# A change to a kernel

A Trainium2 kernel in raw Bass. Each change is traced through the code before it is run; then its result is given, and at the end why.

## The inputs

From the reference program:

~~~python
kernel_name = 'mk_sandwich_d2_jaxref_r8_29ce76'
~~~

The reference program's inputs, by name, type and shape:

~~~text
L0_attn_x: float32 [2, 2048, 128]
L0_attn_Wxproj: float32 [96, 128]
L0_attn_Wdt: float32 [1, 64]
L0_attn_bdt: float32 [1]
L0_attn_Wxs: float32 [16, 128]
L0_attn_A_log: float32 [1, 16]
L0_attn_Wout: float32 [128, 16]
L0_attn_Dp: float32 [128]
L0_ffn_Wg: float32 [8, 128]
L0_ffn_W1: float32 [8, 256, 128]
L0_ffn_W2: float32 [8, 128, 256]
L0_ffn_W3: float32 [8, 256, 128]
L1_attn_gamma: float32 [128]
L1_attn_w_q: float32 [128, 128]
L1_attn_w_kv: float32 [128, 256]
L1_attn_w_out: float32 [128, 128]
L1_ffn_Wg: float32 [8, 128, 512]
L1_ffn_Wu: float32 [8, 128, 512]
L1_ffn_Wd: float32 [8, 512, 128]
L1_ffn_Wr: float32 [128, 8]
~~~

## The kernel

This version passes the check below. Parts that the changes do not touch are left out, as marked.

~~~python
from contextlib import ExitStack
import numpy as np
import concourse.bass as bass
from concourse import mybir
from concourse.bass import ds
F32 = mybir.dt.float32
U32 = mybir.dt.uint32
I32 = mybir.dt.int32
BF16 = mybir.dt.bfloat16
ALU = mybir.AluOpType
ACT = mybir.ActivationFunctionType
AX = mybir.AxisListType
P = 128
NB, L, D = 2, 2048, 128
T = NB * L // P
TB = T // NB
CH = 4
J = TB // CH
W = J * P
NS = 16
E0, CAP, H0 = 8, NB * L // 8, 256
EPS = 1e-5
SEG = NB * L // 16
HD, DH = 8, 16
KW = 24
GR = NB * CH
HALF = DH // 2
VW = HD * (DH + 1)
NR = 1 + HALF + DH
NF = P + NR
KF = NF + HALF
HEAD_AT = ((0, 2, 1, 3), (5, 7, 4, 6))
ROUND = ((0, 2, 4, 6), (1, 3, 5, 7))
NKV = P + HD * KW
E1, H1 = 8, 512
NT = 2 * NB * L // P + E1 - 1
ROUNDS = 15
LEAD = 1
ROWS = D + E0
class Tally:
    def __init__(self, eng, sem):
        self.eng, self.sem, self.base, self.i, self.per, self.k = eng, sem, 0, 0, 0, 0
    def begin(self, i, per):
        self.i, self.per, self.k = i, per, 0
    def end(self, trips):
        assert self.k == self.per or trips == 1, (self.k, self.per)
        self.base += trips * self.k
        self.i, self.per, self.k = 0, 0, 0
    def mark(self, ins):
        ins.then_inc(self.sem, 1)
        self.k += 1
        return self.k
    def wait(self, k=None):
        self.eng.wait_ge(self.sem, LEAD + self.i * self.per + (self.base + (self.k if k is None else k)))
def program(nc, inp, outs):
    with ExitStack() as ctx:
        def sb(name, shape, dt=F32):
            return ctx.enter_context(nc.sbuf_tensor(name, shape, dt))
        leading = []
        def sem(name):
            leading.append(ctx.enter_context(nc.semaphore(name)))
            return leading[-1]
        def sw_sem(name):
            return ctx.enter_context(nc.semaphore(name))
        bank = [ctx.enter_context(nc.psum_tensor(f"bank{i}", [P, 512], F32)) for i in range(8)]
        x1row_dram = nc.dram_tensor("x1row_dram", [T * P, ROWS], F32, kind="Internal").ap()
        score_dram = nc.dram_tensor("score_dram", [E0, T * P], F32, kind="Internal").ap()
        list_dram = nc.dram_tensor("list_dram", [E0 * CAP], I32, kind="Internal").ap()
        sum_dram = nc.dram_tensor("sum_dram", [T * P, D], F32, kind="Internal").ap()
        x3row_dram = nc.dram_tensor("x3row_dram", [T * P, D], F32, kind="Internal").ap()
        y_dram = nc.dram_tensor("y_dram", [2 * T * P + NT * P, D], F32, kind="Internal").ap()
        CON = ("wa", "wxp", "wdt", "bdt", "alog", "wout", "dp", "ident", "wg0")
        LATER = ("blk", "tri", "bits", "low_bit", "iota", "pcol", "tile128", "emask", "wqkv", "gamma", "wo", "wr",
                 "sums_of", "pairs_of", "one_row", "form_main", "form_rest", "form_pair", "form_one", "mask_head", "tri128", "iota_t", "slot_pad", "choice128", "rev8")
        X = sb("X", [P, NB, CH, W])
# ... lines 76 to 79 left out
        def part(at, n, dt=F32):
            v = arena[:, at:at + n]
            return v if dt == F32 else v.bitcast(dt)
        arena2 = sb("arena2", [P, 2848])
        def small(at, n):
            return arena2[:, at:at + n]
# ... lines 86 to 134 left out
        met = sb("met", [P, 4])
# ... lines 136 to 275 left out
        f_xtps = sem("f_xt_in_psum")
        f_xt = sem("f_xt")
        f_gate = sem("f_gate_product")
        f_silu = sem("f_silu")
        f_gated = sem("f_gated")
        f_gtps = sem("f_gated_t_in_psum")
        f_gt = sem("f_gated_t")
        f_y = sem("f_y")
        f_yr = sem("f_y_copied")
        f_st = [sw_sem(f"f_rows_stored_{q}") for q in range(4)]
        f_up = sem("f_up_product")
        g_y = [sem(f"g_results_loaded_{u}") for u in range(2)]
        g_first = sem("g_first_weighted")
        g_sum = sem("g_sum")
        g_nmr = sem("g_shift")
        g_yn = sem("g_normalised")
        g_var = sem("g_var")
        g_rstd = sem("g_rstd")
        g_out = sem("g_out")
        f_weights = sem("f_weight_exp")
        d_scaled = sem("d_weights_scaled")
        c_zst = sw_sem("c_sums_cleared")
        c_srch = sem("c_search_loaded")
        c_cnt = sem("c_count")
        c_tot = sem("c_total")
        c_post = sem("c_post_counts")
        c_postps = sem("c_post_sums")
        c_q = sem("c_slots")
        c_abps = sem("c_slots_by_token")
        c_hot = sem("c_one_hots_compared")
        c_valp = sem("c_places_by_slot")
        c_one = sem("c_one_hots")
        c_lps = sem("c_list_in_psum")
        c_lst = sem("c_list")
        c_lstst = sem("c_list_stored")
        c_idx = sem("c_idx_loaded")
        c_mx = sem("c_max")
        c_mxps = sem("c_max_in_psum")
        c_ex = sem("c_exp")
        c_xg = [sw_sem(f"rows_gathered_{k}") for k in range(4)]
        f_x, F_X = c_xg, 16 * E0
        c_xtps = sem("c_xt_in_psum")
        c_xt = sem("c_xt")
        c_h = sem("c_h")
        c_sg = sem("c_silu")
        c_gg = sem("c_gated")
        c_gtps = sem("c_gt_in_psum")
        c_gt = sem("c_gt")
        c_y = sem("c_y")
        c_wk = sem("c_slot_weight")
        c_wtok = sem("c_token_weights")
        c_wst = sem("c_token_weights_stored")
        c_yw = sem("c_yw")
        c_acc = [sw_sem(f"c_added_{k}") for k in range(4)]
        s_pch = sem("pool_chain")
        s_w1 = sem("ffn1_weights")
        s_w0 = sem("ffn0_weights")
        s_const = sem("const_loaded")
        s_alog = sem("alog_loaded")
        s_x = [sem(f"x_loaded_{c}") for c in range(CH)]
        s_later = sem("later_constants_loaded")
        s_fill = sem("constants_filled")
        s_dvech = sem("dve_chain")
        s_actch = sem("act_chain")
        s_wdt = sem("wdt_product")
        s_wa = sem("wa_ready")
        s_ea = sem("exp_alog")
        a_var = sem("a_var")
        a_rstd = sem("a_rstd")
        a_xnmr = sem("a_shift")
        a_xn = sem("a_xn")
        a_xt_ps = sem("a_xt_in_psum")
        a_xt = sem("a_xt")
        a_proj = sem("a_proj")
        a_lz = sem("a_softplus_parts")
        a_dt = sem("a_dt")
        a_bar = sem("a_bar")
        a_hc = sem("a_hc")
        a_y = sem("a_y")
        a_yvar = sem("a_y_var")
        a_yrstd = sem("a_y_rstd")
        a_ynmr = sem("a_y_shift")
        a_yn = sem("a_yn")
        a_x1var = sem("a_x1_var")
        a_x1rstd = sem("a_x1_rstd")
        a_x1n = sem("a_x1n")
        a_x1t_ps = sem("a_x1t_in_psum")
        a_x1t = sem("a_x1t")
        a_st_ps = sem("a_score_rows_in_psum")
        a_st = sem("a_score_rows")
        a_rowst = sem("a_rows_stored")
        a_scst = sem("a_scores_stored")
        s_out = sem("out_stored")
        def chunks(step):
            for c in range(-2, CH):
                step(c)
        def at_least(eng, signal, n):
            if n > 0:
                eng.wait_ge(signal, LEAD + n)
        def early(g, n):
            return isinstance(g.n, int) and g.n < n
        class Tile:
            def __init__(self, i, k):
                self.n, self.lap, self.ring, self.pair = 4 * i + k, i + k // 4, k % 4, k % 2
        def pipeline(eng, count, step, lead, lag, chain=None, per=0):
            def alone(s):
                if chain:
                    chain.begin(0, 0)
                step(lambda d: Tile(0, s + d) if 0 <= s + d < count else None)
                if chain:
                    chain.end(1)
            for s in range(-lead, 8):
                alone(s)
            trips = (count - 4) // 4 - 2
            with eng.Fori(0, trips) as i:
                if chain:
                    chain.begin(i, 4 * per)
                for k in range(8, 12):
                    step(lambda d: Tile(i, k + d))
                if chain:
                    chain.end(trips)
            for s in range(8 + 4 * trips, count + lag):
                alone(s)
        QKV = (1, 2, 5, 6)
        RISE = (0, 1, 2, 5)
        QUARTERS = [(c, slice(h * T // 2, (h + 1) * T // 2)) for c in range(2) for h in range(2)]
        class Group:
            def __init__(self, i, k):
                self.n, self.b, self.trip = 2 * i + k, k % 2, i + k // 2
                self.place = CH * self.b + self.trip
        def groups(eng, step, lead, lag, first, chain=None, per=0):
            def alone(s):
                if chain:
                    chain.begin(0, 0)
                step(lambda d: Group(0, s + d) if 0 <= s + d < GR else None)
                if chain:
                    chain.end(1)
            last = first + (GR - lead - first) // 2 * 2
            for s in range(-lead, first):
                alone(s)
            with eng.Fori(0, (last - first) // 2) as i:
                if chain:
                    chain.begin(i, 2 * per)
                for k in range(first, first + 2):
                    step(lambda d: Group(i, k + d))
                if chain:
                    chain.end((last - first) // 2)
            for s in range(last, GR + lag):
                alone(s)
        def each_group(step, lag):
            for s in range(GR + lag):
                step(lambda d: Group(0, s + d) if 0 <= s + d < GR else None)
        block = ctx.enter_context(nc.Block())
        x_d = inp["x"].rearrange("(b c j p) d -> c p b j d", b=NB, c=CH, j=J, p=P)
        row_d = x1row_dram.rearrange("(b c j p) d -> c b p j d", b=NB, c=CH, j=J, p=P)
        sum_d = sum_dram.rearrange("(b c j p) d -> c p b j d", b=NB, c=CH, j=J, p=P)
        sc_d = score_dram.rearrange("e (b c w) -> c e b w", b=NB, c=CH)
        Xv = X[:, :, :, :].rearrange("p b c (j d) -> p c b j d", j=J)
        @block.sync
        def _(sp):
            tiles = dict(wqkv=wqkv, gamma=gamma, wo=wo, wr=wr, mask_head=mask_head, sums_of=sums_of, pairs_of=pairs_of,
                         one_row=one_row, form_main=form_main, form_rest=form_rest, form_pair=form_pair, form_one=form_one,
                         tri128=tri128, iota_t=iota_t,
                         slot_pad=slot_pad, choice128=choice128, rev8=rev8, blk=blk, tri=tri, bits=bits, low_bit=low_bit,
                         iota=iota, pcol=pcol, tile128=tile128, emask=emask)
            for c in range(CH):
                for b in range(NB):
                    sp.dma_start(Xv[:, c, b], x_d[c, :, b]).then_inc(s_x[c], 16)
            for name in LATER:
                sp.dma_start(tiles[name][:], inp[name]).then_inc(s_later, 16)
            with sp.Fori(0, CH) as c:
                for b in range(NB):
                    sp.wait_ge(a_x1n, LEAD + c * 2 + b + 1)
                    sp.dma_start(row_d[ds(c, 1), b, :, :, 0:D].rearrange("o p j d -> (o p) j d"),
                                 row[:, b]).then_inc(a_rowst, 16)
                sp.wait_ge(a_st, LEAD + c * 2 + 2)
                sp.dma_start(sc_d[ds(c, 1)].rearrange("o e b w -> (o e) b w"), sT[:]).then_inc(a_scst, 16)
            sp.wait_ge(a_rowst, LEAD + 32 * CH)
            sp.wait_ge(a_scst, LEAD + 16 * CH)
            sp.dma_start(srch[:], score_dram.rearrange("e (s w) -> (e s) w", w=SEG)).then_inc(c_srch, 16)
            sp.dma_start(wgu[:], inp["wgu"]).then_inc(s_w1, 16)
            sp.dma_start(w13[:], inp["w13"]).then_inc(s_w0, 16)
            sp.dma_start(w2[:], inp["w2"]).then_inc(s_w0, 16)
            sp.wait_ge(c_wtok, LEAD + 1)
            sp.dma_start(x1row_dram.rearrange("(t p) d -> p t d", p=P)[:, :, D:ROWS], wtok[:]).then_inc(c_wst, 16)
            sp.wait_ge(c_lst, LEAD + 1)
            sp.dma_start(list_dram.rearrange("(p b) -> p b", b=32), lsti[:]).then_inc(c_lstst, 16)
            sp.wait_ge(c_lstst, LEAD + 16)
            sp.dma_start(idx[:], list_dram.rearrange("(e q k) -> q e k", e=E0, k=4)).then_inc(c_idx, 16)
            for k in range(4):
                sp.wait_ge(c_acc[k], 16 * E0)
            sum_l = sum_dram.rearrange("(g j p) d -> g p j d", j=J, p=P)
            def load_sums(at):
                g = at(0)
                if g:
                    if not early(g, 2):
                        sp.wait_ge(d_x2, LEAD + g.n - 1)
                    sp.dma_start(acc[:, g.b], sum_l[ds(g.place, 1)].rearrange("o p j d -> (o p) j d")).then_inc(d_acc[g.b], 16)
                    if early(g, 2) and g.b:
                        sp.dma_start(wd, inp["wd"]).then_inc(s_w1, 16)
            groups(sp, load_sums, 0, 0, 2)
            row3_d = x3row_dram.rearrange("(g j p) d -> g p j d", j=J, p=P)
            def store_rows(at):
                g = at(0)
                if g:
                    sp.wait_ge(q_row, LEAD + g.n + 1)
                    sp.dma_start(row3_d[ds(g.place, 1)].rearrange("o p j d -> (o p) j d"),
                                 row[:, g.b]).then_inc(q_rowst[g.b], 16)
            groups(sp, store_rows, 0, 0, 0)
            for q in range(4):
                sp.wait_ge(f_st[q], 16 * ((NT - q + 3) // 4))
            y_l = y_dram[0:2 * T * P, :].rearrange("(c g j p) d -> g p c j d", c=2, j=J, p=P)
            out_l = outs[0].rearrange("(g j p) d -> g p j d", j=J, p=P)
            x_l = X[:].rearrange("p b c (j d) -> p (b c) j d", j=J)
            def results(at):
                g, l = at(2), at(-1)
                if g:
                    if not early(g, 2):
                        sp.wait_ge(g_sum, LEAD + g.n - 1)
                    for c in range(2):
                        sp.dma_start(fin[:, g.b, c], y_l[ds(g.place, 1), :, c].rearrange("o p j d -> (o p) j d")).then_inc(
                            g_y[g.b], 16)
                if l:
                    sp.wait_ge(g_out, LEAD + l.n + 1)
                    sp.dma_start(out_l[ds(l.place, 1)].rearrange("o p j d -> (o p) j d"),
                                 x_l[:, ds(l.place, 1)].rearrange("p o j d -> p (o j) d")).then_inc(s_out, 16)
            groups(sp, results, 2, 1, 2)
            sp.wait_ge(s_out, LEAD + 16 * NB * CH)
        @block.gpsimd
        def _(pool):
            nc.gpsimd.memset(mhalf[:], -0.5)
            nc.gpsimd.memset(ones[:], 1.0)
            nc.gpsimd.memset(carry[:], 0.0).then_inc(s_fill, 1)
            pool.wait_ge(s_fill, LEAD + 1)
            nc.gpsimd.memset(onesW[:], 1.0)
            nc.gpsimd.memset(zero[:], 0.0).then_inc(s_fill, 1)
            pool.wait_ge(s_fill, LEAD + 2)
            def factors(c):
                for b in range(NB):
                    if c + 2 < CH:
                        pool.wait_ge(a_var, LEAD + (c + 2) * 2 + b + 1)
                        nc.gpsimd.tensor_tensor(rstdx[:, b], vex[:, b], mhalf[:, 0:J], ALU.pow).then_inc(a_rstd, 1)
                for var, done in ((a_yvar, a_yrstd), (a_x1var, a_x1rstd)):
                    for b in range(NB):
                        if c >= 0:
                            pool.wait_ge(var, LEAD + c * 2 + b + 1)
                            nc.gpsimd.tensor_tensor(rstd[:, b], ve[:, b], mhalf[:, 0:J], ALU.pow).then_inc(done, 1)
            chunks(factors)
            for t in range(T // 4):
                pool.dma_start(sum_dram.rearrange("(t k p) d -> t p k d", p=P, k=4)[t], zero[:]).then_inc(c_zst, 16)
            pool.wait_ge(c_idx, LEAD + 16)
            pool.wait_ge(c_zst, 16 * T // 4)
            pc = Tally(pool, s_pch)
            def pool_gate(n):
                pc.wait()
                pc.mark(nc.gpsimd.tensor_tensor(pgate[:, n:n + 1], ones[:, 0:1], ones[:, 0:1], ALU.add))
            pool.wait_ge(c_wst, LEAD + 16)
            def route0(at):
                n = at(3)
                if n:
                    if early(n, 4):
                        pc.wait()
                        pc.mark(nc.gpsimd.tensor_copy(gcur[:, n.ring:n.ring + 1],
                                                      idx[:, ds(n.lap, 1), n.ring:n.ring + 1].rearrange("p o k -> p (o k)")))
                    else:
                        pool.wait_ge(c_xtps, LEAD + n.n - 3)
                        pool.wait_ge(c_wk, LEAD + n.n - 3)
                    pool_gate(0)
                    nc.gpsimd.indirect_dma_start(xg[:, n.ring], None, x1row_dram,
                                                 bass.IndirectOffsetOnAxis(ap=gcur[:, n.ring:n.ring + 1].bitcast(U32), axis=0)
                                                 ).then_inc(c_xg[n.ring], 16)
                o = at(-3)
                if o:
                    if o.ring == 0 and not early(o, 4):
                        for k in range(4):
                            pool.wait_ge(c_acc[k], 16 * o.lap)
                    pool.wait_ge(c_yw, LEAD + o.n + 1)
                    pool_gate(1)
                    nc.gpsimd.indirect_dma_start(sum_dram, bass.IndirectOffsetOnAxis(ap=scur[:, o.ring:o.ring + 1].bitcast(U32),
                                                                                     axis=0),
                                                 yw[:, o.ring], None, compute_op=ALU.add).then_inc(c_acc[o.ring], 16)
            pipeline(pool, T, route0, 3, 3, pc, 2)
            def power(u, wait, n, done, count=J):
                pool.wait_ge(wait, LEAD + n)
                nc.gpsimd.tensor_tensor(rstd[:, u], ve[:, u], mhalf[:, 0:J], ALU.pow).then_inc(done, 1)
            def key_pass(at):
                g = at(1)
                if g:
                    if not early(g, 2):
                        pool.wait_ge(d_xn, LEAD + g.n - 1)
                    power(g.b, d_fvar, g.n + 1, d_frstd)
                    power(g.b, d_xvar, g.n + 1, d_xrstd)
            groups(pool, key_pass, 1, 0, 2)
            def query_pass(at):
                k = at(-2)
                if k:
                    if not early(k, 2):
                        pool.wait_ge(q_row, LEAD + k.n - 1)
                    power(k.b, q_yvar, k.n + 1, q_yrstd)
                    power(k.b, q_xvar, k.n + 1, q_xrstd)
            each_group(query_pass, 2)
            pool.wait_ge(r_lists, LEAD + 2)
            for u in range(2):
                pool.wait_ge(q_rowst[u], LEAD + 16 * CH)
            def route(at):
                n = at(3)
                if n:
                    if not early(n, 4):
                        pool.wait_ge(f_xtps, LEAD + n.n - 3)
                    pc.wait()
                    pc.mark(nc.gpsimd.tensor_copy(gcur[:, n.ring:n.ring + 1], gidx1[:, ds(n.n, 1)]))
                    pool_gate(0)
                    nc.gpsimd.indirect_dma_start(xr[:, n.ring], None, x3row_dram,
                                                 bass.IndirectOffsetOnAxis(ap=gcur[:, n.ring:n.ring + 1].bitcast(U32), axis=0)
                                                 ).then_inc(f_x[n.ring], 16)
                o = at(-3)
                if o:
                    pc.wait()
                    pool.wait_ge(f_yr, LEAD + o.n + 1)
                    pc.mark(nc.gpsimd.tensor_copy(scur[:, o.ring:o.ring + 1], sidx1[:, ds(o.n, 1)]))
                    pool_gate(1)
                    nc.gpsimd.indirect_dma_start(y_dram, bass.IndirectOffsetOnAxis(ap=scur[:, o.ring:o.ring + 1].bitcast(U32),
                                                                                   axis=0),
                                                 yr[:, o.ring], None).then_inc(f_st[o.ring], 16)
            pipeline(pool, NT, route, 3, 3, pc, 4)
            def last_factor(at):
                g = at(0)
                if g:
                    if not early(g, 2):
                        pool.wait_ge(g_yn, LEAD + g.n - 1)
                    power(g.b, g_var, g.n + 1, g_rstd)
            groups(pool, last_factor, 0, 0, 2)
        @block.scalar
        def _(act):
            ch = Tally(act, s_actch)
            tiles = dict(wa=wa, wxp=wxp, wdt=wdt, bdt=bdt, alog=negA, wout=wout, dp=dp, ident=ident, wg0=wg0)
            for name in CON:
                act.dma_start(tiles[name][:], inp[name]).then_inc(s_const, 16)
            act.wait_ge(s_alog, LEAD + 1)
            nc.scalar.activation(negA[:], negA[:], ACT.Exp).then_inc(s_ea, 1)
            act.wait_ge(s_fill, LEAD + 1)
            ch.begin(0, 0)
            def map_a(c):
                if 0 <= c + 1 < CH:
                    act.wait_ge(a_dt, LEAD + c + 2)
                    at_least(act, a_hc, c + 1)
                    nc.scalar.activation(abar[:], dz[:], ACT.Exp).then_inc(a_bar, 1)
                for b in range(NB):
                    if c >= 0:
                        act.wait_ge(a_ynmr, LEAD + c * 2 + b + 1)
                        for j in range(J):
                            last = nc.scalar.activation(yn[:, b, j], bank[3 + b][:, j * P:(j + 1) * P], ACT.Identity,
                                                        bias=nmr[:, b, j:j + 1], scale=rstd[:, b, j:j + 1])
                        last.then_inc(a_yn, 1)
                for b in range(NB):
                    if c + 2 < CH:
                        act.wait_ge(a_xnmr, LEAD + (c + 2) * 2 + b + 1)
                        at_least(act, a_xt_ps, (c + 1) * 2 + b + 1)
                        for j in range(J):
                            last = nc.scalar.activation(xn[:, b, j], Xv[:, c + 2, b, j], ACT.Identity,
                                                        bias=nmrx[:, b, j:j + 1], scale=rstdx[:, b, j:j + 1])
                        last.then_inc(a_xn, 1)
                for b in range(NB):
                    if c + 2 < CH:
                        act.wait_ge(a_xt_ps, LEAD + (c + 2) * 2 + b + 1)
                        at_least(act, a_y, (c + 1) * 2)
                        nc.scalar.activation(xnTA[:, c % 2, b], bank[b][:], ACT.Copy).then_inc(a_xt, 1)
                if c + 2 < CH:
                    act.wait_ge(a_proj, LEAD + c + 3)
                    at_least(act, a_dt, c + 2)
                    z = bank[2][0:32, :]
                    ch.mark(nc.scalar.activation(az[:], z, ACT.Abs, bias=bdt[:, 0:1]))
                    nc.scalar.activation(rz[:], z, ACT.Relu, bias=bdt[:, 0:1])
                    ch.wait()
                    ch.mark(nc.scalar.activation(ez[:], az[:], ACT.Exp, scale=-1.0))
                    ch.wait()
                    nc.scalar.activation(lz[:], ez[:], ACT.Ln, bias=ones[0:32, 0:1]).then_inc(a_lz, 1)
                for b in range(NB):
                    if c >= 0:
                        act.wait_ge(a_x1t_ps, LEAD + c * 2 + b + 1)
                        at_least(act, a_st_ps, c * 2)
                        nc.scalar.activation(x1T[:, b], bank[5 + b][:], ACT.Copy).then_inc(a_x1t, 1)
                for b in range(NB):
                    if c >= 0:
                        act.wait_ge(a_st_ps, LEAD + c * 2 + b + 1)
                        at_least(act, a_scst, 16 * c)
                        nc.scalar.activation(sT[:, b], bank[b][0:E0, :], ACT.Copy).then_inc(a_st, 1)
            chunks(map_a)
            ch.end(1)
            act.wait_ge(c_mxps, LEAD + 2)
            nc.scalar.activation(base[:, 2:3], bank[4][:, 0:1], ACT.Copy, scale=-1.0).then_inc(c_ex, 1)
            act.wait_ge(c_ex, LEAD + 1)
            nc.scalar.activation(hit[:], srch[:], ACT.Exp, bias=base[:, 2:3]).then_inc(c_ex, 1)
            for q in range(2):
                act.wait_ge(c_hot, LEAD + 2 * q + 1)
                half = slice(q * T // 2, (q + 1) * T // 2)
# ... lines 672 to 690 left out
            def normalise(out, src, b):
                for j in range(J):
                    last = nc.scalar.activation(out(j), src(j), ACT.Identity, bias=nmr[:, b, j:j + 1], scale=rstd[:, b, j:j + 1])
                return last
            def tokens(g):
                return lambda j: X[:].rearrange("p b c (j d) -> p (b c) j d", j=J)[:, ds(g.place, 1), j].rearrange(
                    "p o d -> p (o d)")
            def key_pass(at):
                g, m = at(1), at(0)
                def evict(j):
                    if m:
                        act.wait_ge(d_qkv, LEAD + J * m.n + (j + 1))
                        if not early(m, 1):
                            act.wait_ge(d_added, LEAD + J * (m.n - 1) + (j + 1))
                        qkv = bank[QKV[j]]
                        nc.scalar.activation(kx[:, j, :, P + 1 + HALF:], qkv[:, P:NKV].rearrange("p (h n) -> p h n", h=HD),
                                             ACT.Copy).then_inc(d_kv, 1)
                        nc.scalar.activation(vx[:, j, :, 1:], qkv[:, 0:P].rearrange("p (h e) -> p h e", h=HD),
                                             ACT.Copy).then_inc(d_kv, 1)
# ... lines 710 to 729 left out
                def square(c, out, where):
                    act.wait_ge(q_z, LEAD + 9 * n.n + c + 1)
                    nc.scalar.activation(out, bank[where][:], ACT.Square).then_inc(q_sq, 1)
# ... lines 733 to 749 left out
            each_group(query_pass, 3)
            act.wait_ge(r_choices, LEAD + 2)
            nc.scalar.activation(top[:, 1], top[:, 1], ACT.Exp).then_inc(f_weights, 1)
            for q, (c, t) in enumerate(QUARTERS):
                act.wait_ge(r_one_hots, LEAD + 2 * q + 1)
                nc.scalar.activation(one_hi[:, c, 1, t].rearrange("p t n -> p (t n)"),
                                     one_hi[:, c, 0, t].rearrange("p t n -> p (t n)"), ACT.Copy,
                                     scale=pcol[:, 0:1]).then_inc(r_places, 1)
            def move(at):
                n, m, o = at(1), at(0), at(-1)
                if n:
                    act.wait_ge(f_xtps, LEAD + n.n + 1)
                    if not early(n, 2):
                        act.wait_ge(f_up, LEAD + n.n - 1)
                    nc.scalar.activation(xrT[:, n.pair], bank[(0, 7)[n.pair]][:, 0:D], ACT.Copy).then_inc(f_xt, 1)
                if m:
                    act.wait_ge(f_gate, LEAD + m.n + 1)
                    nc.scalar.activation(sgl[:, m.pair], bank[1 + m.pair][:], ACT.Silu).then_inc(f_silu, 1)
                if o:
                    act.wait_ge(f_gtps, LEAD + o.n + 1)
                    if not early(o, 2):
                        act.wait_ge(f_y, LEAD + o.n - 1)
                    nc.scalar.activation(glT[:, o.pair], bank[5][:], ACT.Copy).then_inc(f_gt, 1)
            pipeline(act, NT, move, 1, 1)
            def finish(at):
                n, m = at(1), at(0)
                if n:
                    act.wait_ge(g_y[n.b], LEAD + 32 * n.trip + 32)
                    for j in range(J):
                        last = nc.scalar.activation(fin[:, n.b, 0, j], fin[:, n.b, 0, j], ACT.Copy,
                                                    scale=wts[:, 0, ds(J * n.place + j, 1)])
                    last.then_inc(g_first, 1)
                if m:
                    act.wait_ge(g_nmr, LEAD + m.n + 1)
                    normalise(lambda j: yn[:, m.b, j], lambda j: yn[:, m.b, j], m.b).then_inc(g_yn, 1)
            groups(act, finish, 1, 0, 2)
        @block.vector
        def _(dve):
            ch = Tally(dve, s_dvech)
            def stats(src, b, mean_var, out, ready):
                nc.vector.memset(gate[:], 0.0)
                for j in range(J):
                    last = nc.vector.bn_stats(st[:, b, j], src(j))
                ch.mark(last)
                ch.wait()
                nc.vector.memset(gate[:], 0.0)
                for j in range(J):
                    last = nc.vector.bn_aggr(mean_var[:, b, j], st[:, b, j])
                ch.mark(last)
                ch.wait()
                nc.vector.tensor_scalar(out[:, b], mean_var[:, b, :, 1], EPS, None, ALU.add).then_inc(ready, 1)
            ch.begin(0, 0)
            def first_stats(c):
                for b in range(NB):
                    dve.wait_ge(s_x[c], LEAD + 32)
                    at_least(dve, a_xn, (c - 1) * 2 + b + 1)
                    stats(lambda j: Xv[:, c, b, j], b, mvx, vex, a_var)
            dve.wait_ge(s_out, LEAD + 0)
            first_stats(0)
            dve.wait_ge(s_const, LEAD + 16 * len(CON))
            nc.vector.tensor_scalar(negA[:], negA[:], 85.0, None, ALU.min).then_inc(s_alog, 1)
            nc.vector.tensor_scalar(diagD[:], ident[:], dp[:, 0:1], None, ALU.mult)
            dve.wait_ge(s_ea, LEAD + 1)
            nc.vector.tensor_scalar(negA[:], negA[:], -1.0, None, ALU.mult)
            dve.wait_ge(s_wdt, LEAD + 1)
            nc.vector.tensor_copy(wa[:, 0, 0:NS], bank[7][:, 0:NS])
            nc.vector.tensor_copy(wa[:, 1, NS:2 * NS], bank[7][:, 0:NS]).then_inc(s_wa, 1)
            PJ = bank[2]
            def vector_a(c):
                if -1 <= c < CH - 2:
                    first_stats(c + 2)
                if 0 <= c + 1 < CH:
                    dve.wait_ge(a_lz, LEAD + c + 2)
                    ch.mark(nc.vector.tensor_scalar(dz[:], ez[:], 1.0, 1.0, ALU.add, ALU.subtract))
                    ch.wait()
                    ch.mark(nc.vector.tensor_tensor(dz[:], ez[:], dz[:], ALU.subtract))
                    ch.wait()
                    ch.mark(nc.vector.tensor_tensor(dz[:], dz[:], lz[:], ALU.add))
                    ch.wait()
                    ch.mark(nc.vector.tensor_tensor(dtt[:], dz[:], rz[:], ALU.add))
                    ch.wait()
                    nc.vector.tensor_scalar(dz[:], dtt[:], negA[:, 0:1], -200.0, ALU.mult, ALU.max).then_inc(a_dt, 1)
                if c >= 0:
                    for b in range(NB):
                        dve.wait_ge(a_y, LEAD + c * 2 + b + 1)
                        stats(lambda j: bank[3 + b][:, j * P:(j + 1) * P], b, mv, ve, a_yvar)
                    for b in range(NB):
                        dve.wait_ge(a_yrstd, LEAD + c * 2 + b + 1)
                        nc.vector.scalar_tensor_tensor(nmr[:, b], mv[:, b, :, 0], -1.0, rstd[:, b], ALU.mult,
                                                       ALU.mult).then_inc(a_ynmr, 1)
                for b in range(NB):
                    if c + 2 < CH:
                        dve.wait_ge(a_rstd, LEAD + (c + 2) * 2 + b + 1)
                        at_least(dve, a_xn, (c + 1) * 2 + b + 1)
                        nc.vector.scalar_tensor_tensor(nmrx[:, b], mvx[:, b, :, 0], -1.0, rstdx[:, b], ALU.mult,
                                                       ALU.mult).then_inc(a_xnmr, 1)
                if 0 <= c + 1 < CH:
                    ch.mark(nc.vector.tensor_tensor(bx[:], dtt[:], PJ[32:64, :], ALU.mult))
                    ch.wait()
                    ch.mark(nc.vector.tensor_tensor(bx[:], bx[:], PJ[96:128, :], ALU.mult))
                    ch.wait()
                    dve.wait_ge(a_bar, LEAD + c + 2)
                    ch.mark(nc.vector.tensor_tensor_scan(hh[:], abar[:], bx[:], carry[:, 0:1], ALU.mult, ALU.add))
                    ch.wait()
                    nc.vector.tensor_copy(carry[:], hh[:, W - 1:W])
                    at_least(dve, a_y, (c + 1) * 2)
                    nc.vector.tensor_tensor(hc[:], hh[:], PJ[64:96, :], ALU.mult).then_inc(a_hc, 1)
                if c >= 0:
                    for b in range(NB):
                        dve.wait_ge(a_yn, LEAD + c * 2 + b + 1)
                        xc = Xv[:, c, b]
                        ch.mark(nc.vector.tensor_tensor(xc, xc, yn[:, b], ALU.add))
                        ch.wait()
                        stats(lambda j: Xv[:, c, b, j], b, mv, ve, a_x1var)
                    for b in range(NB):
# ... lines 865 to 871 left out
            ch.end(1)
            dve.wait_ge(s_later, LEAD + 16 * len(LATER))
            total = bank[7]
            def count(thr, out, junk):
                return nc.vector.tensor_scalar(junk[:], srch[:], thr.bitcast(F32), None, ALU.is_ge, ALU.add, accum_out=out)
# ... lines 877 to 1036 left out
            def shift(u, wait, n, done):
                dve.wait_ge(wait, LEAD + n)
                nc.vector.scalar_tensor_tensor(nmr[:, u], mv[:, u, :, 0], -1.0, rstd[:, u], ALU.mult,
                                               ALU.mult).then_inc(done, 1)
# ... lines 1041 to 1101 left out
                def divide(g, half):
                    dve.wait_ge(q_back, LEAD + 2 * g.n + half + 1)
                    of_two = bank[6 + half][:].rearrange("p (n e) -> p n e", e=32)
                    ch.mark(nc.vector.tensor_scalar(rden[:, half], of_two[:, :, 0], 1e-5, None, ALU.max))
                    ch.wait()
                    ch.mark(nc.vector.reciprocal(rden[:, half], rden[:, half]))
                    ch.wait()
                    nc.vector.tensor_tensor(o_rows[:, g.b, 2 * half:2 * half + 2].rearrange("p j (h e) -> p (j h) e", h=HD),
                                            of_two[:, :, 1:DH + 1], rden[:, half].unsqueeze(2).to_broadcast([P, 2 * HD, DH]),
                                            ALU.mult).then_inc(q_o, 1)
# ... lines 1112 to 1149 left out
            def do(ins):
                ch.mark(ins)
                ch.wait()
# ... lines 1153 to 1193 left out
            def across(v, n):
                return v.unsqueeze(2).to_broadcast([P, T // 2, n])
            def along(v):
                return v.unsqueeze(1).to_broadcast([P, T // 2, v.shape[-1]])
# ... lines 1198 to 1202 left out
                nc.vector.tensor_tensor(one_hi[:, c, 2, t], one_hi[:, c, 0, t], across(choice_b[:, c, t], NT),
                                        ALU.mult).then_inc(r_one_hots, 1)
            dve.wait_ge(r_added, LEAD + 1)
            ch.begin(0, 0)
            do(nc.vector.tensor_tensor(sif[:], bank[3][:, 0:NT], slot_pad[:], ALU.mult))
            do(nc.vector.tensor_tensor(sif[:], slot_pad[:], sif[:], ALU.subtract))
            do(nc.vector.tensor_tensor(sif[:], sif[:], bank[3][:, NT:2 * NT], ALU.add))
            do(nc.vector.tensor_tensor(sif[:], sif[:], bank[3][:, 2 * NT:3 * NT], ALU.add))
            do(nc.vector.tensor_copy(sidx1[:], sif[:]))
            nc.vector.tensor_scalar(gidx1[:], sidx1[:], T * P - 1, None, ALU.bitwise_and).then_inc(r_lists, 1)
            dve.wait_ge(f_weights, LEAD + 1)
            do(nc.vector.tensor_scalar(wts[:, 0], top[:, 1], 1.0, None, ALU.add))
            do(nc.vector.reciprocal(wts[:, 0], wts[:, 0]))
            do(nc.vector.tensor_tensor(wts[:, 1], wts[:, 0], top[:, 1], ALU.mult))
            ch.end(1)
            def gated(at):
                m, o = at(0), at(-2)
                if m:
                    dve.wait_ge(f_silu, LEAD + m.n + 1)
                    dve.wait_ge(f_up, LEAD + m.n + 1)
                    if not early(m, 2):
                        dve.wait_ge(f_gtps, LEAD + m.n - 1)
                    nc.vector.tensor_tensor(gl[:, m.pair], sgl[:, m.pair], bank[3 + m.pair][:], ALU.mult).then_inc(f_gated, 1)
                if o:
                    dve.wait_ge(f_y, LEAD + o.n + 1)
                    if not early(o, 4):
                        dve.wait_ge(f_st[o.ring], 16 * o.lap)
                    nc.vector.tensor_copy(yr[:, o.ring], bank[6][:, 0:D]).then_inc(f_yr, 1)
            pipeline(dve, NT, gated, 0, 2)
            def finish(at):
                m, l = at(0), at(-1)
                if m:
                    dve.wait_ge(g_first, LEAD + m.n + 1)
                    dve.wait_ge(g_y[m.b], LEAD + 32 * m.trip + 32)
                    if not early(m, 2):
                        dve.wait_ge(g_out, LEAD + m.n - 1)
                    for j in range(J):
                        last = nc.vector.scalar_tensor_tensor(yn[:, m.b, j], fin[:, m.b, 1, j],
                                                              wts[:, 1, ds(J * m.place + j, 1)], fin[:, m.b, 0, j], ALU.mult,
                                                              ALU.add)
                    last.then_inc(g_sum, 1)
                    dve.wait_ge(g_sum, LEAD + m.n + 1)
                    stats1(lambda j: yn[:, m.b, j], m.b, g_var)
                if l:
                    dve.wait_ge(g_yn, LEAD + l.n + 1)
                    xc = xl[:, ds(l.place, 1)].rearrange("p o j d -> p (o j) d")
                    nc.vector.tensor_tensor(xc, xc, yn[:, l.b], ALU.add).then_inc(g_out, 1)
                if m:
                    dve.wait_ge(g_rstd, LEAD + m.n + 1)
                    ch.mark(nc.vector.scalar_tensor_tensor(nmr[:, m.b], mv[:, m.b, :, 0], -1.0, rstd[:, m.b], ALU.mult,
                                                           ALU.mult))
                    ch.wait()
                    nc.vector.tensor_tensor(nmr[:, m.b], nmr[:, m.b], shift2[:, ds(m.place, 1)].rearrange("p o j -> p (o j)"),
                                            ALU.add).then_inc(g_nmr, 1)
            groups(dve, finish, 0, 1, 2, ch, 3)
        @block.tensor
        def _(pe):
            for each in leading:
                pe.sem_inc(each, LEAD)
            pe.wait_ge(s_const, LEAD + 16 * len(CON))
            nc.tensor.matmul(bank[7][:, 0:NS], wxp[:], wdt[:], start=True, stop=True).then_inc(s_wdt, 1)
            pe.wait_ge(s_wa, LEAD + 1)
            def products_a(c):
                def outputs(b):
                    if 0 <= c + 1 < CH:
                        pe.wait_ge(a_hc, LEAD + c + 2)
                        at_least(pe, a_yn, (c + 1) * 2)
                        for j in range(J):
                            y = bank[3 + b][:, j * P:(j + 1) * P]
                            nc.tensor.matmul(y, xnTA[:, (c + 1) % 2, b, j * P:(j + 1) * P], diagD[:], start=True, stop=False)
                            last = nc.tensor.matmul(y, hc[:, j * P:(j + 1) * P], wout[:, b], start=False, stop=True)
                        last.then_inc(a_y, 1)
                for b in range(NB):
                    if c + 2 < CH:
                        pe.wait_ge(a_xn, LEAD + (c + 2) * 2 + b + 1)
                        at_least(pe, a_st, c * 2)
                        at_least(pe, a_xt, (c + 2) * 2)
                        for j in range(J):
                            last = nc.tensor.transpose(bank[b][:, j * P:(j + 1) * P], xn[:, b, j], ident[:])
                        last.then_inc(a_xt_ps, 1)
                if c + 2 < CH:
                    at_least(pe, a_hc, c + 2)
                    for b in range(NB):
                        pe.wait_ge(a_xt, LEAD + (c + 2) * 2 + b + 1)
                        last = nc.tensor.matmul(bank[2][:], wa[:, b], xnTA[:, c % 2, b], start=(b == 0), stop=(b == NB - 1))
                    last.then_inc(a_proj, 1)
                outputs(0)
                outputs(1)
                for b in range(NB):
                    if c >= 0:
                        pe.wait_ge(a_x1n, LEAD + c * 2 + b + 1)
                        at_least(pe, a_x1t, c * 2)
                        for j in range(J):
                            last = nc.tensor.transpose(bank[5 + b][:, j * P:(j + 1) * P], row[:, b, j], ident[:])
                        last.then_inc(a_x1t_ps, 1)
                for b in range(NB):
                    if c >= 0:
                        pe.wait_ge(a_x1t, LEAD + c * 2 + b + 1)
                        if c + 2 < CH:
                            pe.wait_ge(a_xt, LEAD + (c + 2) * 2 + b + 1)
                        at_least(pe, a_st, c * 2)
                        nc.tensor.matmul(bank[b][0:E0, :], wg0[:], x1T[:, b], start=True, stop=True).then_inc(a_st_ps, 1)
            chunks(products_a)
            pe.wait_ge(s_later, LEAD + 16 * len(LATER))
            def total(r, columns):
                pe.wait_ge(c_cnt, LEAD + r + 1)
                nc.tensor.matmul(bank[7][:, 0:columns], blk[:], cntb[:, 0:columns], start=True, stop=True).then_inc(c_tot, 1)
            total(0, 1)
            with pe.Fori(0, ROUNDS) as i:
                total(i + 1, 3)
            total(ROUNDS + 1, 1)
            pe.wait_ge(c_post, LEAD + 1)
            nc.tensor.matmul(bank[6][:, 0:1], blk[:], cg[:, 0:1], start=True, stop=True)
            nc.tensor.transpose(bank[3][0:1, 0:P], cg[:, 3:4], ident[:]).then_inc(c_mxps, 1)
            nc.tensor.matmul(bank[6][:, 1:2], tri[:], cg[:, 1:2], start=True, stop=True).then_inc(c_postps, 1)
# ... lines 1318 to 1381 left out
                def qkv(j):
                    if m:
                        if not early(m, 1):
                            pe.wait_ge(d_kv, LEAD + 2 * (J * (m.n - 1) + (j + 1)))
                        nc.tensor.matmul(bank[QKV[j]][:, 0:NKV], xnT[:, m.b, j * P:(j + 1) * P], wqkv[:, 0:NKV], start=True,
                                         stop=True).then_inc(d_qkv, 1)
                def accumulate(a, j):
                    if a:
                        pe.wait_ge(d_prod, LEAD + J * a.n + (j + 1))
                        pe.wait_ge(d_kv, LEAD + 2 * (J * a.n + j) + 2)
                        for g_ in range(2):
                            for q in range(4):
                                h = HEAD_AT[g_][q]
                                last = nc.tensor.matmul(bank[3 + a.b][32 * q:32 * q + DH + 1, g_ * NF:(g_ + 1) * NF],
                                                        vx[:, j, h], kx[:, j, h, 0:NF], start=False, stop=False,
                                                        skip_group_check=True)
                        last.then_inc(d_added, 1)
# ... lines 1399 to 1444 left out
                def rise(which):
                    for c, h in enumerate(ROUND[which]):
                        s_ = slice(32 * (h // 2), 32 * (h // 2) + 32)
                        nc.tensor.matmul(bank[RISE[c]][:], sums_of[s_, h % 2], qT[s_, n.place], start=True,
                                         stop=True).then_inc(q_z, 1)
                def apply(g, which):
                    for h in ROUND[which]:
                        u, q = h // 4, HEAD_AT[h // 4].index(h)
                        nc.tensor.matmul(bank[3 + u][32 * q:32 * q + 32, :], state[:, g.b, (4 * u + q) * 32:(4 * u + q + 1) * 32],
                                         squares[:, h], start=True, stop=False, skip_group_check=True)
# ... lines 1455 to 1523 left out
            for q, (c, t) in enumerate(QUARTERS):
                pe.wait_ge(r_places, LEAD + q + 1)
                pe.wait_ge(r_one_hots, LEAD + 2 * q + 2)
                for n in range(t.start, t.stop):
                    last = nc.tensor.matmul(bank[3][:, 0:3 * NT].rearrange("p (k n) -> p k n", k=3), one_lo[:, c, n],
                                            one_hi[:, c, :, n], start=(q == 0 and n == 0),
                                            stop=(q == len(QUARTERS) - 1 and n == T - 1))
            last.then_inc(r_added, 1)
            pe.wait_ge(s_w1, LEAD + 32)
# ... lines 1533 to 1566 left out
def kernel(**inputs):
# ... lines 1568 to 1660 left out
    for name, a in arrays.items():
        a = np.ascontiguousarray(a)
        feed[f"in_{name}"] = a
        inp[name] = nc.dram_tensor(f"in_{name}", a.shape, mybir.dt.from_np(a.dtype), kind="ExternalInput").ap()
    out = nc.dram_tensor("out_0", (T * P, D), F32, kind="ExternalOutput").ap()
# ... lines 1666 to 1669 left out
~~~

## The check

Each version is built for the chip and then run in the instruction-level simulator with its race detector on. The run must end, and the outputs must be finite and agree with the reference within bounds. A version can fail by a data race, a semaphore race, a deadlock, NaN or inf, wrong values, a read of memory that it has not written, or a refusal by the build. The simulator fills memory that was never written with NaN and refuses most reads of bytes that still belong to an earlier tile.

## Change 1, to the kernel above

~~~diff
--- before.py
+++ after.py
@@ -330,6 +330,7 @@
         s_pch = sem("pool_chain")
         s_w1 = sem("ffn1_weights")
         s_w0 = sem("ffn0_weights")
+        opening = len(leading)
         s_const = sem("const_loaded")
         s_alog = sem("alog_loaded")
         s_x = [sem(f"x_loaded_{c}") for c in range(CH)]
@@ -509,6 +510,8 @@
             pool.wait_ge(s_fill, LEAD + 1)
             nc.gpsimd.memset(onesW[:], 1.0)
             nc.gpsimd.memset(zero[:], 0.0).then_inc(s_fill, 1)
+            for each in leading[opening // 3:2 * opening // 3]:
+                pool.sem_inc(each, LEAD)
             pool.wait_ge(s_fill, LEAD + 2)
             def factors(c):
                 for b in range(NB):
@@ -611,6 +614,8 @@
             tiles = dict(wa=wa, wxp=wxp, wdt=wdt, bdt=bdt, alog=negA, wout=wout, dp=dp, ident=ident, wg0=wg0)
             for name in CON:
                 act.dma_start(tiles[name][:], inp[name]).then_inc(s_const, 16)
+            for each in leading[2 * opening // 3:opening]:
+                act.sem_inc(each, LEAD)
             act.wait_ge(s_alog, LEAD + 1)
             nc.scalar.activation(negA[:], negA[:], ACT.Exp).then_inc(s_ea, 1)
             act.wait_ge(s_fill, LEAD + 1)
@@ -1257,7 +1262,7 @@
             groups(dve, finish, 0, 1, 2, ch, 3)
         @block.tensor
         def _(pe):
-            for each in leading:
+            for each in leading[opening:] + leading[0:opening // 3]:
                 pe.sem_inc(each, LEAD)
             pe.wait_ge(s_const, LEAD + 16 * len(CON))
             nc.tensor.matmul(bank[7][:, 0:NS], wxp[:], wdt[:], start=True, stop=True).then_inc(s_wdt, 1)
~~~

### Trace

1. The hunks in order.
 - Hunk 1 records `opening = len(leading)` after `s_w0`. It creates no semaphore.
 - Hunk 2 has Pool add LEAD to `leading[opening // 3:2 * opening // 3]`, between the `zero` memset and `pool.wait_ge(s_fill, LEAD + 2)`.
 - Hunk 3 has the scalar engine add LEAD to `leading[2 * opening // 3:opening]`, after its nine constant DMAs and before its `s_alog` wait.
 - Hunk 4 cuts PE's list to `leading[opening:] + leading[0:opening // 3]`.
 - No buffer, bank, shape or address changes.

2. Does each semaphore still get LEAD exactly once? `2 * opening // 3` parses as `(2 * opening) // 3` in both places. With opening = 100 the pieces are 0..32 on PE, 33..65 on Pool, 66..99 on the scalar engine and 100.. on PE. The bounds are shared expressions, so no remainder loses or doubles an entry. `leading` is complete before the block bodies read it. `sw_sem` names (`f_st`, `c_xg`, `c_acc`, `c_zst`) never enter the list, as before, and their waits carry no LEAD.

3. Can the new increments sit behind a wait that needs them? Pool first passes `pool.wait_ge(s_fill, LEAD + 1)`. `s_fill` is declared after `opening`, so PE supplies its 1 and the `carry` memset the other 1. The scalar engine has no wait before its increments. PE increments before any wait. No cycle arises at the start.

4. What did the old order guarantee? `dve.wait_ge(s_out, LEAD + 0)` is the DVE's first wait, and `s_out` is the last visible name added to `leading`. Formerly, passing it meant that PE had issued every lead. Now `s_out` closes `leading[opening:]`, and PE's first third comes afterwards; the other two thirds are on other engines. Question: can a producer add twice to a semaphore of the first `opening` before its lead is ordered, so that a wait for LEAD + 1 is met by two producer increments instead of lead plus one?

5. Names after `opening` come first: `s_const`, `s_alog`, `s_x`, `s_later`, `s_fill`, `s_dvech`, `s_actch`, `s_wdt`, `s_wa`, `s_ea`, all `a_*`, `s_out`. PE still issues these in declaration order ending with `s_out`, so the DVE's first `a_var` mark and `s_dvech` mark follow their leads. SP's early `s_x` and `s_later` DMAs are awaited at full totals (LEAD + 32, LEAD + 16 * len(LATER)), which need every increment. `s_fill` is unchanged: Pool's second increment follows its wait for 2. Nothing here moved.

6. Now the first `opening` names: visible ones are `f_*`, `g_*`, `c_*`, `d_scaled`, `s_pch`, `s_w1`, `s_w0`. The printed phase A (`factors`, `map_a`, `products_a`, `first_stats`) uses only `a_*`, `s_*` and the two chains, none from this set. The earliest visible uses are `c_srch` on SP and `c_cnt` from the DVE, both after phase A. Some lines of `vector_a` are left out; the printed ones name no opening semaphore.

7. Is the DVE ordered after each third by then?
 - PE's third precedes its `s_wdt` matmul, and the DVE waits `s_wdt` at LEAD + 1.
 - The scalar third precedes the Exp marking `s_ea`, and the DVE waits `s_ea` at LEAD + 1.
 - Pool's third precedes every `a_rstd` mark, and the DVE waits `a_rstd` (c = -2, b = 0: LEAD + 1).

 All three waits come before `c_cnt`, so its marks follow every lead. For a middle count round, PE's wait at `LEAD + r + 1` therefore counts one lead plus r + 1 marks.

8. The other engines. SP waits `a_x1n` before `c_srch`, `s_w1` and `s_w0`; that mark is the late normalisation result, downstream of `a_y`, and `a_y` needs `a_xt` from the scalar engine and `a_rstd` from Pool. PE takes `a_xn`/`a_xt` and `a_hc` before leaving phase A. The scalar engine takes `a_ynmr`, a DVE mark downstream of all three. Pool takes `a_yvar`, likewise downstream, before its first `pc.wait()`.

9. `s_pch` changes engine: it is third from the end of the opening set, so the scalar engine leads it. Pool's first `pc.wait()` asks LEAD + 0 = 1, met only by that lead; its first `pc.mark` brings 2, and the next wait asks 2. In the loop, begin/end keep base consistent. The last trips of `route` use the same tally, so the count closes.

10. Neighbours: an increment by the sequencer need not wait for an engine instruction, and the Trainium skill's PSUM page warns that such an increment is no completion signal. These leads signal no data; only their issue before later instructions is used. Pool's `zero` memset still marks its own `s_fill`, and the scalar DMAs keep `s_const`.

11. Forecast: the riskiest change is that `s_out` no longer covers the opening set. The DVE waits on `s_wdt`, `s_ea` and `a_rstd` restore the order before any of that set is used in printed code. A pass is expected; the remaining doubt is an opening semaphore used early in an omitted line.

Verdict before the run: it passes the check (chance of passing: 87 in 100).

### Result

The version passed the check. It also gave the right result on a Trainium2 chip.

## Why change 1 passed

A near version failed with a semaphore race:

~~~text
SemaphoreRace: DVE (I-2397) increments semaphore 228:a_var from 2 to 3 and is not ordered after Pool (I-395)'s wait for it >= 2, which can be met by PE (I-4844) (incremented it to 1) and also by this update: on hardware the wait may pass after either.
~~~

From that version to this one:

~~~diff
--- before.py
+++ after.py
@@ -445,6 +445,4 @@
             for name in LATER:
                 sp.dma_start(tiles[name][:], inp[name]).then_inc(s_later, 16)
-            for each in leading[opening // 2:opening]:
-                sp.sem_inc(each, LEAD)
             with sp.Fori(0, CH) as c:
                 for b in range(NB):
@@ -513,5 +511,5 @@
             nc.gpsimd.memset(onesW[:], 1.0)
             nc.gpsimd.memset(zero[:], 0.0).then_inc(s_fill, 1)
-            for each in leading[0:opening // 2]:
+            for each in leading[opening // 3:2 * opening // 3]:
                 pool.sem_inc(each, LEAD)
             pool.wait_ge(s_fill, LEAD + 2)
@@ -617,4 +615,6 @@
             for name in CON:
                 act.dma_start(tiles[name][:], inp[name]).then_inc(s_const, 16)
+            for each in leading[2 * opening // 3:opening]:
+                act.sem_inc(each, LEAD)
             act.wait_ge(s_alog, LEAD + 1)
             nc.scalar.activation(negA[:], negA[:], ACT.Exp).then_inc(s_ea, 1)
@@ -810,4 +810,5 @@
                     at_least(dve, a_xn, (c - 1) * 2 + b + 1)
                     stats(lambda j: Xv[:, c, b, j], b, mvx, vex, a_var)
+            dve.wait_ge(s_out, LEAD + 0)
             first_stats(0)
             dve.wait_ge(s_const, LEAD + 16 * len(CON))
@@ -1262,5 +1263,5 @@
         @block.tensor
         def _(pe):
-            for each in leading[opening:]:
+            for each in leading[opening:] + leading[0:opening // 3]:
                 pe.sem_inc(each, LEAD)
             pe.wait_ge(s_const, LEAD + 16 * len(CON))
~~~

The easiest place to break was the start of phase A. The DVE marks `a_var` twice in `first_stats(0)`, and Pool waits for `a_var` at `LEAD + (c + 2) * 2 + b + 1`, which is 2 at c = -2, b = 0. That 2 is meant to be PE's lead plus the first mark.

In the near version no wait held the DVE back until `a_var` had its lead: its waits on `s_x[0]` and `s_dvech` need only leads that PE issues earlier in its list. Its message says that Pool's wait for >= 2 "can be met by PE (I-4844)", which took `a_var` to 1, and also by DVE (I-2397), which raised it from 2 to 3. The lead and the two marks were unordered, so two marks could stand in for lead plus mark.

Here `dve.wait_ge(s_out, LEAD + 0)` stands before `first_stats(0)`. PE's list is `leading[opening:] + leading[0:opening // 3]`, and `s_out` is the last name in the first piece. Passing the wait therefore means that `a_var` already has its lead.

The thirds that `s_out` no longer covers are ordered by the DVE's waits on `s_wdt` (PE), `s_ea` (scalar engine) and `a_rstd` (Pool), all before its first mark of `c_cnt`. The rule, that a wait must not be met by different increments, comes from the check and the message.

The trace in hindsight. The forecast was right. Steps 4 and 5 decided it: the DVE's wait on `s_out` still follows every lead in `leading[opening:]`, so its first `a_var` mark comes after the lead. Step 7 closes the other risk with `s_wdt`, `s_ea` and `a_rstd`.



Step 6 rested on the left-out lines of `vector_a`, as it said. Step 8 did so without saying it, since the line that marks `a_x1n` is not printed. The result settles both doubts for the checker: no opening semaphore is raced early. The chip run settles only that the result was right there.

To carry over. When the initial increments of semaphores are divided among engines, check for each wait that every mark it does not count is ordered after the wait, or after the lead and the marks that it counts, including leads that the old sentinel semaphore no longer covers.
